# Routing chain of the next group moved earlier in the pipeline: evacuation order of the normalised activations, and slots of routing, top-two, gate reciprocal and gate transpose

A Trainium2 kernel in raw Bass, reviewed for correctness before it was run.

## The reference

~~~python
import numpy as np
import jax
import jax.numpy as jnp
def _softmax(x, axis=-1):
    return jax.nn.softmax(x, axis=axis)
def _gelu(x):
    return jax.nn.gelu(x, approximate=True)
def _silu(x):
    return jax.nn.silu(x)
def _sigmoid(x):
    return jax.nn.sigmoid(x)
def _layernorm(x, axis=-1, eps=1e-05):
    m = jnp.mean(x, axis=axis, keepdims=True)
    v = jnp.var(x, axis=axis, keepdims=True)
    return (x - m) / jnp.sqrt(v + eps)
def _scatter_add(tgt, idx, src, axis=0):
    return tgt.at[idx].add(src)
def _segment_sum(src, seg, n):
    return jax.ops.segment_sum(src, seg, n)
kernel_name = 'mk_adj_ffn_d1_adj_r2_cd444f'
def setup_inputs(seed: int=0):
    np.random.seed(seed)
    _w = jnp.asarray
    def _rec_inputs():
        import jax
        import jax.numpy as jnp
        _gk = jax.random.key(seed)
        x = 7.22e-05 + 1 * jax.random.normal(jax.random.fold_in(_gk, 1), (128, 128, 128), jnp.float32)
        _a = jax.random.bernoulli(jax.random.fold_in(_gk, 2), 0.125, (128, 128, 128))
        _a = jnp.logical_or(_a, jnp.swapaxes(_a, -1, -2))
        _a = jnp.logical_or(_a, jnp.eye(128, dtype=bool))
        _af = _a.astype(jnp.float32)
        _af = _af * jax.random.uniform(jax.random.fold_in(_gk, 3), (128, 128, 128), jnp.float32, 0.05, 1)
        adj = _af
        return (x, adj)
    x, adj = _rec_inputs()
    def _L0_gnn_setup():
        import jax, jax.numpy as jnp
        import numpy as np
        MIN_VALUE = 1e-10
        key = jax.random.key(seed)
        k1, k2, k3, k4, k5 = jax.random.split(key, 5)
        B, N, F, P = (32, 512, 128, 128)
        x = jax.random.normal(k1, (B, N, F), dtype=jnp.float32)
        adjacency_matrix = jax.random.uniform(k2, (B, N, N), dtype=jnp.float32)
        bound = 1.0 / np.sqrt(F)
        W = jax.random.uniform(k3, (P, F), minval=-bound, maxval=bound, dtype=jnp.float32)
        b = jax.random.uniform(k4, (P,), minval=-bound, maxval=bound, dtype=jnp.float32)
        alpha = jax.random.uniform(k5, (1,), dtype=jnp.float32)
        return {'x': x, 'adjacency_matrix': adjacency_matrix, 'W': W, 'b': b, 'alpha': alpha}
    _L0_gnn_all = _L0_gnn_setup()
    _L0_gnn_in = {k: v for k, v in _L0_gnn_all.items() if k in ('W', 'b', 'alpha')}
    del _L0_gnn_all
    def _L0_ffn_setup():
        import jax, jax.numpy as jnp
        import numpy as np
        E = 8
        K = 2
        D = 128
        H = 256
        DOUT = 128
        EPS = 1e-05
        key = jax.random.key(seed)
        ks = jax.random.split(key, 9)
        s = 0.02
        return {'x': jax.random.normal(ks[0], (4, 4096, D), jnp.float32), 'gamma': 1.0 + 0.05 * jax.random.normal(ks[1], (D,), jnp.float32), 'beta': 0.05 * jax.random.normal(ks[2], (D,), jnp.float32), 'Wr': 0.01 * jax.random.normal(ks[3], (D, E), jnp.float32), 'br': jnp.zeros((E,), jnp.float32), 'W1': s * jax.random.normal(ks[4], (E, D, H), jnp.float32), 'b1': s * jax.random.normal(ks[5], (E, H), jnp.float32), 'W2': s * jax.random.normal(ks[6], (E, H, DOUT), jnp.float32), 'b2': s * jax.random.normal(ks[7], (E, DOUT), jnp.float32)}
    _L0_ffn_all = _L0_ffn_setup()
    _L0_ffn_in = {k: v for k, v in _L0_ffn_all.items() if k in ('gamma', 'beta', 'Wr', 'br', 'W1', 'b1', 'W2', 'b2')}
    del _L0_ffn_all
    return {'x': x, 'adj': adj, 'L0_gnn_W': _L0_gnn_in['W'], 'L0_gnn_b': _L0_gnn_in['b'], 'L0_gnn_alpha': _L0_gnn_in['alpha'], 'L0_ffn_gamma': _L0_ffn_in['gamma'], 'L0_ffn_beta': _L0_ffn_in['beta'], 'L0_ffn_Wr': _L0_ffn_in['Wr'], 'L0_ffn_br': _L0_ffn_in['br'], 'L0_ffn_W1': _L0_ffn_in['W1'], 'L0_ffn_b1': _L0_ffn_in['b1'], 'L0_ffn_W2': _L0_ffn_in['W2'], 'L0_ffn_b2': _L0_ffn_in['b2']}
def reference(x, adj, L0_gnn_W, L0_gnn_b, L0_gnn_alpha, L0_ffn_gamma, L0_ffn_beta, L0_ffn_Wr, L0_ffn_br, L0_ffn_W1, L0_ffn_b1, L0_ffn_W2, L0_ffn_b2):
    import jax
    import jax.numpy as jnp
    def _L0_gnn_ref(x, adjacency_matrix, W, b, alpha):
        import jax, jax.numpy as jnp
        import numpy as np
        MIN_VALUE = 1e-10
        deg = adjacency_matrix.sum(axis=-1)
        deg = jnp.where(deg != 0, deg, 1.0)
        d_inv_sqrt = deg ** (-0.5)
        norm_adj = d_inv_sqrt[:, :, None] * adjacency_matrix * d_inv_sqrt[:, None, :]
        alpha_eff = jnp.maximum(alpha[0], MIN_VALUE)
        N = adjacency_matrix.shape[1]
        a_plus = norm_adj + alpha_eff * jnp.eye(N, dtype=adjacency_matrix.dtype)
        h = jnp.einsum('bnm,bmf->bnf', a_plus, x)
        return jnp.einsum('bnf,pf->bnp', h, W) + b
    def _L0_ffn_ref(x, gamma, beta, Wr, br, W1, b1, W2, b2):
        import jax, jax.numpy as jnp
        import numpy as np
        E = 8
        K = 2
        D = 128
        H = 256
        DOUT = 128
        EPS = 1e-05
        mu = jnp.mean(x, axis=-1, keepdims=True)
        var = jnp.mean(jnp.square(x - mu), axis=-1, keepdims=True)
        xn = (x - mu) * jax.lax.rsqrt(var + EPS) * gamma + beta
        logits = jnp.einsum('bsd,de->bse', xn, Wr) + br
        top_vals, top_idx = jax.lax.top_k(logits, K)
        w = jax.nn.softmax(top_vals, axis=-1)
        w_full = jnp.einsum('bsk,bske->bse', w, jax.nn.one_hot(top_idx, E, dtype=w.dtype))
        y = jnp.zeros(x.shape[:-1] + (DOUT,), x.dtype)
        for e in range(E):
            h = jax.nn.gelu(jnp.einsum('bsd,dh->bsh', xn, W1[e]) + b1[e], approximate=False)
            y_e = jnp.einsum('bsh,hd->bsd', h, W2[e]) + b2[e]
            y = y + y_e * w_full[..., e, None]
        return y
    x = x + _L0_gnn_ref(_layernorm(x, axis=-1), adj, L0_gnn_W, L0_gnn_b, L0_gnn_alpha)
    x = x + _L0_ffn_ref(_layernorm(x, axis=-1), L0_ffn_gamma, L0_ffn_beta, L0_ffn_Wr, L0_ffn_br, L0_ffn_W1, L0_ffn_b1, L0_ffn_W2, L0_ffn_b2)
    return x
_drawn_inputs = setup_inputs
def setup_inputs(seed=0):
    import zlib
    import numpy as np
    out = dict(_drawn_inputs(seed))
    spreads = {'L0_ffn_br': (0.0, 0.1)}
    factors = {'L0_ffn_gamma': 8.0,
     'L0_ffn_beta': 8.0,
     'L0_ffn_Wr': 3.323,
     'L0_ffn_b1': 8.0,
     'L0_ffn_b2': 4.177}
    for name, (base, spread) in spreads.items():
        noise = np.random.default_rng([zlib.crc32(name.encode()), seed]).standard_normal(out[name].shape)
        drawn = base * np.exp(spread * noise) if base else spread * noise
        out[name] = jnp.asarray(drawn.astype(out[name].dtype))
    for name, factor in factors.items():
        out[name] = (out[name] * factor).astype(out[name].dtype)
    return out
~~~

## The kernel before

This version passed the check below.

~~~python
import math
from contextlib import ExitStack
import concourse.bass as bass
from concourse import mybir
F32 = mybir.dt.float32
F32R = mybir.dt.float32r
U32 = mybir.dt.uint32
ALU = mybir.AluOpType
ACT = mybir.ActivationFunctionType
AX = mybir.AxisListType
P = 128
T = 4
N = T * P
EPS = 1e-5
MIN_ALPHA = 1e-10
def after(group, n):
    half, parity = group
    return half + (parity + n) // 2, (parity + n) % 2
def number(group):
    return 2 * group[0] + group[1]
def build(nc, x, adj, W, b, alpha, gamma, beta, Wr, br, W1, b1, W2, b2, out):
    G = x.shape[0] // T
    E = W1.shape[0]
    C = W1.shape[2] // P
    K = E * C
    ROWS = K + E + 2
    HB = 2 * C
    FULL = (2, 4, 6)
    SPLIT = [e for e in range(E) if e not in FULL]
    S = len(SPLIT)
    PAIR = 2
    def exists(group):
        half, parity = group
        return not isinstance(half, int) or 0 <= 2 * half + parity < G
    def count(per_group, group, k):
        return per_group * number(group) + k
    def split_count(group, e):
        return count(S, group, SPLIT.index(e) + 1)
    x_v = x.rearrange("(g t) n f -> g n t f", t=T)
    adj_v = adj.rearrange("(g t) n m -> g n t m", t=T)
    out_v = out.rearrange("(g t) n f -> g n t f", t=T)
    ctx = ExitStack()
    with ctx:
        def sb(name, shape, dt=F32):
            return ctx.enter_context(nc.sbuf_tensor(name, shape, dt))
        def ps(name, shape):
            return ctx.enter_context(nc.psum_tensor(name, shape, F32))
        def sem(name):
            return ctx.enter_context(nc.semaphore(name))
        gates_dram = nc.dram_tensor("gates_scratch", (2, E, T, P), F32, kind="Internal").ap()
        ident = sb("ident", [P, P])
        minus_half = sb("minus_half", [P, 2 * T])
        euler = sb("euler", [P, T])
        iota_e = sb("iota_e", [P, E])
        small_rows = sb("small_rows", [P, P])
        small_cols = sb("small_cols", [P, P])
        b1_col = small_cols[:, 0:K]
        b2_col = small_cols[:, K:K + E]
        gamma_col = small_cols[:, K + E:K + E + 1]
        beta_col = small_cols[:, K + E + 1:K + E + 2]
        W_sb = sb("W_sb", [P, P])
        WT = sb("WT", [P, P])
        bias_bc = sb("bias_bc", [P, P])
        br_bc = sb("br_bc", [P, E])
        alpha_bc = sb("alpha_bc", [P, 1])
        alpha_eff = sb("alpha_eff", [P, 1])
        Wr_sb = sb("Wr_sb", [P, E])
        w_raw = sb("w_raw", [P, K * P])
        W1_hi = sb("W1_hi", [P, K * P], F32R)
        W1_lo = sb("W1_lo", [P, K * P], F32R)
        W2_hi = sb("W2_hi", [P, K * P], F32R)
        W2_lo = sb("W2_lo", [P, K * P], F32R)
        xt = sb("xt", [P, 2, T, P])
        at = sb("at", [P, 2, T, P])
        x_stats = sb("x_stats", [P, T, 6])
        x_mv = sb("x_mv", [P, T, 2])
        neg_mean = sb("neg_mean", [P, T])
        deg = sb("deg", [P, T])
        pow_in = sb("pow_in", [P, 2 * T])
        pow_out = sb("pow_out", [P, 2, 2 * T])
        r_d = sb("r_d", [P, T])
        neg_mean_r_d = sb("neg_mean_r_d", [P, T])
        alpha_deg = sb("alpha_deg", [P, T])
        xs = sb("xs", [P, T, P])
        a2 = sb("a2", [P, T, P])
        a2T = sb("a2T", [P, N])
        hT = sb("hT", [P, N])
        xb = sb("xb", [P, T, P])
        x1 = sb("x1", [P, 2, T, P])
        x1_stats = sb("x1_stats", [P, T, 6])
        x1_mv = sb("x1_mv", [P, T, 2])
        var2 = sb("var2", [P, T])
        neg_mean2 = sb("neg_mean2", [P, T])
        s2 = sb("s2", [P, T])
        neg_mean_s2 = sb("neg_mean_s2", [P, T])
        xc = sb("xc", [P, T, P])
        xn = sb("xn", [P, N])
        x_hi = sb("x_hi", [P, 2, N], F32R)
        x_lo = sb("x_lo", [P, 2, N], F32R)
        logits = sb("logits", [P, T, E])
        top_v = sb("top_v", [P, T, 8])
        top_i = sb("top_i", [P, T, 8], U32)
        gap = sb("gap", [P, T])
        z = sb("z", [P, T])
        z1 = sb("z1", [P, T])
        g12 = sb("g12", [P, T, 2])
        hot = sb("hot", [P, T, 2, E])
        hot_g = sb("hot_g", [P, T, 2, E])
        gates = sb("gates", [P, P])
        gatesT = sb("gatesT", [P, P])
        gate_bc = sb("gate_bc", [P, 2, E, N])
        h32 = sb("h32", [P, 4, C, N])
        h_hi = sb("h_hi", [P, 4, C, N], F32R)
        h_lo = sb("h_lo", [P, 4, C, N], F32R)
        gated = sb("gated", [P, 2, N])
        acc = sb("acc", [P, 2, N])
        out_sb = sb("out_sb", [P, 2, T, P])
        ps_h = [ps(f"ps_h{k}", [P, N]) for k in range(HB)]
        ps_y = [ps(f"ps_y{k}", [P, N]) for k in range(2)]
        ps_a = ps("ps_a", [P, N])
        ps_b = ps("ps_b", [P, N])
        small_loaded = sem("small_loaded")
        w1_loaded, w2_loaded = sem("w1_loaded"), sem("w2_loaded")
        x_loaded = [sem(f"x_loaded{k}") for k in range(2)]
        adj_loaded = [sem(f"adj_loaded{k}") for k in range(2)]
        zeroed, ident_ready, consts_ready = sem("zeroed"), sem("ident_ready"), sem("consts_ready")
        setup_ps, setup_sb = sem("setup_ps"), sem("setup_sb")
        w_hi_done, w_split = sem("w_hi_done"), sem("w_split")
        alpha_ready = sem("alpha_ready")
        x_stats_ready, x_mv_ready = sem("x_stats_ready"), sem("x_mv_ready")
        deg_ready, pow_in_ready, pow_out_ready = sem("deg_ready"), sem("pow_in_ready"), sem("pow_out_ready")
        r_d_ready, scales_ready = sem("r_d_ready"), sem("scales_ready")
        xs_ready, a2_ready, xb_ready = sem("xs_ready"), sem("a2_ready"), sem("xb_ready")
        a2T_ps, a2T_ready = sem("a2T_ps"), sem("a2T_ready")
        hT_ps, hT_ready = sem("hT_ps"), sem("hT_ready")
        conv_ps, x1_ready = sem("conv_ps"), sem("x1_ready")
        x1_stats_ready, x1_mv_ready = sem("x1_stats_ready"), sem("x1_mv_ready")
        s2_scale_ready = sem("s2_scale_ready")
        var2_ready, s2_ready, xc_ready = sem("var2_ready"), sem("s2_ready"), sem("xc_ready")
        xcT_ps, xn_ready, x_hi_ready, x_lo_ready = sem("xcT_ps"), sem("xn_ready"), sem("x_hi_ready"), sem("x_lo_ready")
        logits_ps, logits_ready = sem("logits_ps"), sem("logits_ready")
        top_v_ready, top_ready = sem("top_v_ready"), sem("top_ready")
        z_ready, z1_ready, g1_ready, g2_ready = sem("z_ready"), sem("z1_ready"), sem("g1_ready"), sem("g2_ready")
        hot_ready, hot_g_ready, gates_ready = sem("hot_ready"), sem("hot_g_ready"), sem("gates_ready")
        gatesT_ps, gatesT_ready = sem("gatesT_ps"), sem("gatesT_ready")
        gates_stored = sem("gates_stored")
        gate_loaded = [sem(f"gate_loaded{k}") for k in range(E // PAIR)]
        hidden_ps, gelu_done = sem("hidden_ps"), sem("gelu_done")
        h_hi_ready, h_lo_ready = sem("h_hi_ready"), sem("h_lo_ready")
        y_ps, gated_ready, acc_ready = sem("y_ps"), sem("gated_ready"), sem("acc_ready")
        yT_ps, out_ready = sem("yT_ps"), sem("out_ready")
        stored = [sem(f"stored{k}") for k in range(2)]
        block = ctx.enter_context(nc.Block())
        def run(eng, start, body):
            start()
            body((0, 0))
            body((0, 1))
            with eng.Fori(1, G // 2 - 1) as half:
                body((half, 0))
                body((half, 1))
            body((G // 2 - 1, 0))
            body((G // 2 - 1, 1))
        @block.sync
        def _(sp):
            def load(g):
                p = g[1]
                if exists(after(g, -2)):
                    sp.wait_ge(xs_ready, count(1, after(g, -2), 1))
                    sp.wait_ge(a2_ready, count(1, after(g, -2), 1))
                    sp.wait_ge(xb_ready, count(1, after(g, -2), 1))
                sp.dma_start(xt[:, p], x_v[number(g)]).then_inc(x_loaded[p], 16)
                sp.dma_start(at[:, p], adj_v[number(g)]).then_inc(adj_loaded[p], 16)
            def spread_gates(g):
                p = g[1]
                sp.wait_ge(gatesT_ready, count(1, g, 1))
                if exists(after(g, -1)):
                    for k in range(E // PAIR):
                        sp.wait_ge(gate_loaded[k], count(16, after(g, -1), 16))
                sp.dma_start(gates_dram[p].rearrange("e t n -> t e n"), gatesT[0:T * E, :]).then_inc(gates_stored, 16)
                sp.wait_ge(gates_stored, count(16, g, 16))
                if exists(after(g, -2)):
                    sp.wait_ge(gated_ready, count(E, after(g, -2), E))
                for k in range(E // PAIR):
                    src = gates_dram[p, PAIR * k:PAIR * (k + 1)].rearrange("e t n -> (e t n)").partition_broadcast(P)
                    sp.dma_start(gate_bc[:, p, PAIR * k:PAIR * (k + 1), :].rearrange("p e n -> p (e n)"), src) \
                        .then_inc(gate_loaded[k], 16)
            def store(g):
                sp.wait_ge(out_ready, count(1, g, 1))
                sp.dma_start(out_v[number(g)], out_sb[:, g[1]]).then_inc(stored[g[1]], 16)
            def start():
                load((0, 0))
                sp.dma_start(W_sb[:, :], W).then_inc(small_loaded, 16)
                sp.dma_start(bias_bc[:, :], b.partition_broadcast(P)).then_inc(small_loaded, 16)
                sp.dma_start(br_bc[:, :], br.partition_broadcast(P)).then_inc(small_loaded, 16)
                sp.dma_start(alpha_bc[:, :], alpha.partition_broadcast(P)).then_inc(small_loaded, 16)
                sp.dma_start(Wr_sb[:, :], Wr).then_inc(small_loaded, 16)
                sp.wait_ge(zeroed, 1)
                sp.dma_start(small_rows[0:K, :], b1.rearrange("e (c p) -> (e c) p", p=P)).then_inc(small_loaded, 16)
                sp.dma_start(small_rows[K:K + E, :], b2).then_inc(small_loaded, 16)
                sp.dma_start(small_rows[K + E:K + E + 1, :], gamma.partition_broadcast(1)).then_inc(small_loaded, 16)
                sp.dma_start(small_rows[K + E + 1:ROWS, :], beta.partition_broadcast(1)).then_inc(small_loaded, 16)
                sp.dma_start(w_raw[:, :].rearrange("p (e h) -> p e h", e=E),
                             W1.rearrange("e d h -> d e h")).then_inc(w1_loaded, 16)
                load((0, 1))
                sp.wait_ge(w_split, 1)
                sp.dma_start(w_raw[:, :].rearrange("p (k o) -> p k o", o=P),
                             W2.rearrange("e (c p) o -> p (e c) o", p=P)).then_inc(w2_loaded, 16)
                spread_gates((0, 0))
            def body(g):
                if exists(after(g, 2)):
                    load(after(g, 2))
                if exists(after(g, -1)):
                    store(after(g, -1))
                if exists(after(g, 1)):
                    spread_gates(after(g, 1))
            run(sp, start, body)
            store((G // 2 - 1, 1))
            for p in range(2):
                sp.wait_ge(stored[p], 16 * (G // 2))
        SMALL_LOADS = 9 * 16
        @block.gpsimd
        def _(pool):
            def degree_pow(g):
                pool.wait_ge(pow_in_ready, count(1, g, 1))
                if exists(after(g, -2)):
                    pool.wait_ge(x1_ready, count(1, after(g, -2), 1))
                nc.gpsimd.tensor_tensor(pow_out[:, g[1], :], pow_in[:, :], minus_half[:, :], ALU.pow) \
                    .then_inc(pow_out_ready, 1)
                if exists(after(g, -1)):
                    pool.wait_ge(xs_ready, count(1, after(g, -1), 1))
                    pool.wait_ge(a2_ready, count(1, after(g, -1), 1))
                pool.wait_ge(pow_out_ready, count(1, g, 1))
                nc.gpsimd.tensor_tensor(r_d[:, :], pow_out[:, g[1], 0:T], pow_out[:, g[1], T:2 * T], ALU.mult) \
                    .then_inc(r_d_ready, 1)
                nc.gpsimd.tensor_scalar(alpha_deg[:, :], pow_in[:, T:2 * T], alpha_eff[:, 0:1], None, ALU.mult)
                pool.wait_ge(r_d_ready, count(1, g, 1))
                nc.gpsimd.tensor_tensor(neg_mean_r_d[:, :], r_d[:, :], neg_mean[:, :], ALU.mult) \
                    .then_inc(scales_ready, 1)
            def add_bias(g):
                pool.wait_ge(x_loaded[g[1]], 16 * g[0] + 16)
                if exists(after(g, -1)):
                    pool.wait_ge(x1_ready, count(1, after(g, -1), 1))
                nc.gpsimd.tensor_tensor(xb[:, :, :], xt[:, g[1]], bias_bc[:, None, :].broadcast_to([P, T, P]), ALU.add) \
                    .then_inc(xb_ready, 1)
            def norm_pow(g):
                if exists(after(g, -1)):
                    pool.wait_ge(xc_ready, count(1, after(g, -1), 1))
                pool.wait_ge(var2_ready, count(1, g, 1))
                nc.gpsimd.tensor_tensor(s2[:, :], var2[:, :], minus_half[:, 0:T], ALU.pow).then_inc(s2_ready, 1)
                pool.wait_ge(s2_ready, count(1, g, 1))
                nc.gpsimd.tensor_tensor(neg_mean_s2[:, :], s2[:, :], neg_mean2[:, :], ALU.mult) \
                    .then_inc(s2_scale_ready, 1)
            def gate(g):
                pool.wait_ge(top_ready, count(1, g, 1))
                nc.gpsimd.tensor_tensor(z[:, :], euler[:, :], gap[:, :], ALU.pow).then_inc(z_ready, 1)
                pool.wait_ge(consts_ready, 1)
                pool.wait_ge(z_ready, count(1, g, 1))
                nc.gpsimd.tensor_scalar(z1[:, :], z[:, :], 1.0, None, ALU.add).then_inc(z1_ready, 1)
                pool.wait_ge(g1_ready, count(1, g, 1))
                nc.gpsimd.tensor_tensor(g12[:, :, 1], g12[:, :, 0], z[:, :], ALU.mult).then_inc(g2_ready, 1)
                pool.wait_ge(hot_ready, count(1, g, 1))
                pool.wait_ge(g2_ready, count(1, g, 1))
                nc.gpsimd.tensor_tensor(hot_g[:, :, :, :], hot[:, :, :, :],
                                        g12[:, :, :, None].broadcast_to([P, T, 2, E]), ALU.mult).then_inc(hot_g_ready, 1)
                if exists(after(g, -1)):
                    pool.wait_ge(gatesT_ps, count(1, after(g, -1), 1))
                pool.wait_ge(hot_g_ready, count(1, g, 1))
                nc.gpsimd.tensor_tensor(gates[:, 0:T * E].rearrange("p (t e) -> p t e", e=E), hot_g[:, :, 0, :],
                                        hot_g[:, :, 1, :], ALU.add).then_inc(gates_ready, 1)
            def start():
                nc.gpsimd.memset(ident[:, :], 0.0).then_inc(ident_ready, 1)
                nc.gpsimd.memset(small_rows[:, :], 0.0).then_inc(zeroed, 1)
                nc.gpsimd.memset(gates[:, :], 0.0)
                nc.gpsimd.memset(minus_half[:, :], -0.5)
                nc.gpsimd.memset(euler[:, :], math.e)
                nc.gpsimd.iota(iota_e[:, :], [[1, E]], base=0, channel_multiplier=0,
                               allow_small_or_imprecise_dtypes=True).then_inc(consts_ready, 1)
                pool.wait_ge(ident_ready, 1)
                nc.gpsimd.affine_select(out=ident[:, :], in_=ident[:, :], compare_op=ALU.not_equal, fill=1.0,
                                        base=0, pattern=[[-1, P]], channel_multiplier=1).then_inc(ident_ready, 1)
                pool.wait_ge(small_loaded, SMALL_LOADS)
                nc.gpsimd.tensor_scalar(alpha_eff[:, :], alpha_bc[:, :], MIN_ALPHA, None, ALU.max).then_inc(alpha_ready, 1)
                pool.wait_ge(alpha_ready, 1)
                pool.wait_ge(consts_ready, 1)
                degree_pow((0, 0))
                add_bias((0, 0))
                norm_pow((0, 0))
                degree_pow((0, 1))
                gate((0, 0))
                add_bias((0, 1))
            def body(g):
                if exists(after(g, 1)):
                    norm_pow(after(g, 1))
                if exists(after(g, 2)):
                    degree_pow(after(g, 2))
                if exists(after(g, 1)):
                    gate(after(g, 1))
                if exists(after(g, 2)):
                    add_bias(after(g, 2))
            run(pool, start, body)
        @block.scalar
        def _(act):
            def hidden(g, e):
                if e >= 4 or exists(after(g, -1)):
                    act.wait_ge(y_ps, count(E, g, e - 3))
                for c in range(C):
                    k = C * e + c
                    act.wait_ge(hidden_ps, count(K, g, k + 1))
                    nc.scalar.activation(h32[:, e % 4, c, :], ps_h[k % HB][:, :], ACT.Gelu, bias=b1_col[:, k:k + 1]) \
                        .then_inc(gelu_done, 1)
                if e in SPLIT:
                    act.wait_ge(gelu_done, count(K, g, C * (e + 1)))
                    nc.scalar.activation(h_hi[:, e % 4], h32[:, e % 4], ACT.Copy).then_inc(h_hi_ready, 1)
            def scale_x(g):
                act.wait_ge(scales_ready, count(1, g, 1))
                if exists(after(g, -1)):
                    act.wait_ge(hT_ps, count(1, after(g, -1), 1))
                for t in range(T):
                    last = nc.scalar.activation(xs[:, t, :], xt[:, g[1], t, :], ACT.Identity,
                                                bias=neg_mean_r_d[:, t:t + 1], scale=r_d[:, t:t + 1])
                last.then_inc(xs_ready, 1)
            def scale_x1(g):
                act.wait_ge(s2_scale_ready, count(1, g, 1))
                if exists(after(g, -1)):
                    act.wait_ge(xcT_ps, count(1, after(g, -1), 1))
                for t in range(T):
                    last = nc.scalar.activation(xc[:, t, :], x1[:, g[1], t, :], ACT.Identity,
                                                bias=neg_mean_s2[:, t:t + 1], scale=s2[:, t:t + 1])
                last.then_inc(xc_ready, 1)
            def evacuate_a2T(g):
                act.wait_ge(a2T_ps, count(1, g, 1))
                if exists(after(g, -1)):
                    act.wait_ge(hT_ps, count(1, after(g, -1), 1))
                nc.scalar.activation(a2T[:, :], ps_b[:, :], ACT.Copy).then_inc(a2T_ready, 1)
            def evacuate_hT(g):
                act.wait_ge(hT_ps, count(1, g, 1))
                if exists(after(g, -1)):
                    act.wait_ge(conv_ps, count(1, after(g, -1), 1))
                nc.scalar.activation(hT[:, :], ps_b[:, :], ACT.Copy).then_inc(hT_ready, 1)
            def scale_xn(g):
                act.wait_ge(xcT_ps, count(1, g, 1))
                if exists(after(g, -1)):
                    act.wait_ge(logits_ps, count(1, after(g, -1), 1))
                    act.wait_ge(x_lo_ready, count(1, after(g, -1), 1))
                if exists(after(g, -2)):
                    act.wait_ge(hidden_ps, count(K, after(g, -2), K))
                nc.scalar.activation(x_hi[:, g[1], :], ps_a[:, :], ACT.Identity, bias=beta_col, scale=gamma_col) \
                    .then_inc(x_hi_ready, 1)
                nc.scalar.activation(xn[:, :], ps_a[:, :], ACT.Identity, bias=beta_col, scale=gamma_col) \
                    .then_inc(xn_ready, 1)
            def evacuate_gatesT(g):
                act.wait_ge(gatesT_ps, count(1, g, 1))
                if exists(after(g, -1)):
                    act.wait_ge(gates_stored, count(16, after(g, -1), 16))
                nc.scalar.activation(gatesT[:, :], ps_a[:, 0:P], ACT.Copy).then_inc(gatesT_ready, 1)
            def start():
                act.wait_ge(setup_ps, 1)
                nc.scalar.activation(small_cols[:, :], ps_a[:, 0:P], ACT.Copy)
                nc.scalar.activation(WT[:, :], ps_a[:, P:2 * P], ACT.Copy).then_inc(setup_sb, 1)
                act.wait_ge(setup_sb, 1)
                scale_x((0, 0))
                evacuate_a2T((0, 0))
                evacuate_hT((0, 0))
                scale_x1((0, 0))
                scale_xn((0, 0))
                evacuate_gatesT((0, 0))
                scale_x((0, 1))
                evacuate_a2T((0, 1))
                hidden((0, 0), 0)
                hidden((0, 0), 1)
            def body(g):
                steps = {0: evacuate_hT, 2: scale_x1, 4: scale_xn, 7: evacuate_gatesT}
                for s in range(E):
                    if s + 2 < E:
                        hidden(g, s + 2)
                    elif exists(after(g, 1)):
                        hidden(after(g, 1), s + 2 - E)
                    if s in steps and exists(after(g, 1)):
                        steps[s](after(g, 1))
                    if s == 5 and exists(after(g, 2)):
                        scale_x(after(g, 2))
                    if s == 7 and exists(after(g, 2)):
                        evacuate_a2T(after(g, 2))
            run(act, start, body)
        @block.vector
        def _(dve):
            def split_weights(loaded, n, hi, lo):
                dve.wait_ge(loaded, 16)
                nc.vector.tensor_copy(hi[:, :], w_raw[:, :]).then_inc(w_hi_done, 1)
                dve.wait_ge(w_hi_done, n)
                nc.vector.tensor_tensor(lo[:, :], w_raw[:, :], hi[:, :].bitcast(F32), ALU.subtract).then_inc(w_split, 1)
            def front_stats(g):
                p = g[1]
                dve.wait_ge(x_loaded[p], 16 * g[0] + 16)
                for t in range(T):
                    last = nc.vector.bn_stats(x_stats[:, t, :], xt[:, p, t, :])
                last.then_inc(x_stats_ready, 1)
                dve.wait_ge(adj_loaded[p], 16 * g[0] + 16)
                dve.wait_ge(x_stats_ready, count(1, g, 1))
                nc.vector.reduce_sum(deg[:, :], at[:, p], AX.X).then_inc(deg_ready, 1)
                for t in range(T):
                    last = nc.vector.bn_aggr(x_mv[:, t, :], x_stats[:, t, :])
                last.then_inc(x_mv_ready, 1)
                dve.wait_ge(deg_ready, count(1, g, 1))
                if exists(after(g, -1)):
                    dve.wait_ge(scales_ready, count(1, after(g, -1), 1))
                nc.vector.scalar_tensor_tensor(pow_in[:, T:2 * T], deg[:, :], 0.0, deg[:, :], ALU.is_equal, ALU.add)
                dve.wait_ge(x_mv_ready, count(1, g, 1))
                nc.vector.tensor_scalar(neg_mean[:, :], x_mv[:, :, 0], -1.0, None, ALU.mult)
                nc.vector.tensor_scalar(pow_in[:, 0:T], x_mv[:, :, 1], EPS, None, ALU.add).then_inc(pow_in_ready, 1)
            def front_scale(g):
                p = g[1]
                dve.wait_ge(scales_ready, count(1, g, 1))
                if exists(after(g, -1)):
                    dve.wait_ge(a2T_ps, count(1, after(g, -1), 1))
                for t in range(T):
                    last = nc.vector.scalar_tensor_tensor(a2[:, t, :], ident[:, :], alpha_deg[:, t:t + 1],
                                                          at[:, p, t, :], ALU.mult, ALU.add)
                last.then_inc(a2_ready, 1)
            def residual(g):
                p = g[1]
                dve.wait_ge(xb_ready, count(1, g, 1))
                if exists(after(g, -2)):
                    dve.wait_ge(out_ready, count(1, after(g, -2), 1))
                dve.wait_ge(conv_ps, count(1, g, 1))
                for t in range(T):
                    last = nc.vector.scalar_tensor_tensor(x1[:, p, t, :], ps_b[:, t * P:(t + 1) * P],
                                                          pow_out[:, p, T + t:T + t + 1], xb[:, t, :],
                                                          ALU.mult, ALU.add)
                last.then_inc(x1_ready, 1)
                dve.wait_ge(x1_ready, count(1, g, 1))
                for t in range(T):
                    last = nc.vector.bn_stats(x1_stats[:, t, :], x1[:, p, t, :])
                last.then_inc(x1_stats_ready, 1)
                dve.wait_ge(ident_ready, 2)
                dve.wait_ge(x1_stats_ready, count(1, g, 1))
                for t in range(T):
                    last = nc.vector.bn_aggr(x1_mv[:, t, :], x1_stats[:, t, :])
                last.then_inc(x1_mv_ready, 1)
                dve.wait_ge(x1_mv_ready, count(1, g, 1))
                if exists(after(g, -1)):
                    dve.wait_ge(s2_scale_ready, count(1, after(g, -1), 1))
                nc.vector.tensor_scalar(neg_mean2[:, :], x1_mv[:, :, 0], -1.0, None, ALU.mult)
                nc.vector.tensor_scalar(var2[:, :], x1_mv[:, :, 1], 1.0 + EPS, EPS * EPS, ALU.mult, ALU.add) \
                    .then_inc(var2_ready, 1)
            def split_x(g):
                dve.wait_ge(x_hi_ready, count(1, g, 1))
                dve.wait_ge(xn_ready, count(1, g, 1))
                if exists(after(g, -2)):
                    dve.wait_ge(hidden_ps, count(K, after(g, -2), K))
                nc.vector.tensor_tensor(x_lo[:, g[1], :], xn[:, :], x_hi[:, g[1], :].bitcast(F32), ALU.subtract) \
                    .then_inc(x_lo_ready, 1)
            def top_two(g):
                dve.wait_ge(logits_ps, count(1, g, 1))
                nc.vector.tensor_tensor(logits[:, :, :], ps_b[:, 0:T * E].rearrange("p (t e) -> p t e", e=E),
                                        br_bc[:, None, :].broadcast_to([P, T, E]), ALU.add).then_inc(logits_ready, 1)
                dve.wait_ge(ident_ready, 2)
                dve.wait_ge(logits_ready, count(1, g, 1))
                if exists(after(g, -1)):
                    dve.wait_ge(z_ready, count(1, after(g, -1), 1))
                for t in range(T):
                    last = nc.vector.max(top_v[:, t, :], logits[:, t, :])
                last.then_inc(top_v_ready, 1)
                dve.wait_ge(top_v_ready, count(1, g, 1))
                nc.vector.tensor_tensor(gap[:, :], top_v[:, :, 1], top_v[:, :, 0], ALU.subtract)
                for t in range(T):
                    last = nc.vector.max_index(top_i[:, t, :], top_v[:, t, :], logits[:, t, :])
                last.then_inc(top_ready, 1)
                dve.wait_ge(top_ready, count(1, g, 1))
                if exists(after(g, -1)):
                    dve.wait_ge(hot_g_ready, count(1, after(g, -1), 1))
                nc.vector.tensor_tensor(hot[:, :, :, :], iota_e[:, None, None, :].broadcast_to([P, T, 2, E]),
                                        top_i[:, :, 0:2, None].broadcast_to([P, T, 2, E]), ALU.is_equal) \
                    .then_inc(hot_ready, 1)
            def gate_reciprocal(g):
                dve.wait_ge(z1_ready, count(1, g, 1))
                if exists(after(g, -1)):
                    dve.wait_ge(hot_g_ready, count(1, after(g, -1), 1))
                nc.vector.reciprocal(g12[:, :, 0], z1[:, :]).then_inc(g1_ready, 1)
            def split_h(g, e):
                dve.wait_ge(h_hi_ready, split_count(g, e))
                if e >= 4 or exists(after(g, -1)):
                    dve.wait_ge(y_ps, count(E, g, e - 3))
                nc.vector.tensor_tensor(h_lo[:, e % 4], h32[:, e % 4], h_hi[:, e % 4].bitcast(F32), ALU.subtract) \
                    .then_inc(h_lo_ready, 1)
            def gate_y(g, e):
                dve.wait_ge(y_ps, count(E, g, e + 1))
                if e % PAIR == 0:
                    dve.wait_ge(gate_loaded[e // PAIR], count(16, g, 16))
                if e == 0:
                    to = acc[:, g[1], :]
                    if exists(after(g, -2)):
                        dve.wait_ge(yT_ps, count(1, after(g, -2), 1))
                else:
                    to = gated[:, e % 2, :]
                    if e > 2 or exists(after(g, -1)):
                        dve.wait_ge(acc_ready, count(E - 1, g, max(e - 2, 0)))
                nc.vector.scalar_tensor_tensor(to, ps_y[e % 2][:, :], b2_col[:, e:e + 1], gate_bc[:, g[1], e, :],
                                               ALU.add, ALU.mult).then_inc(gated_ready, 1)
            def accumulate(g, e):
                dve.wait_ge(gated_ready, count(E, g, e + 1))
                if e > 1:
                    dve.wait_ge(acc_ready, count(E - 1, g, e - 1))
                nc.vector.tensor_tensor(acc[:, g[1], :], acc[:, g[1], :], gated[:, e % 2, :], ALU.add) \
                    .then_inc(acc_ready, 1)
            def finish(g):
                dve.wait_ge(yT_ps, count(1, g, 1))
                if exists(after(g, -2)):
                    dve.wait_ge(stored[g[1]], 16 * g[0])
                nc.vector.tensor_tensor(out_sb[:, g[1]], ps_a[:, :].rearrange("p (t f) -> p t f", t=T), x1[:, g[1]],
                                        ALU.add).then_inc(out_ready, 1)
            def start():
                dve.wait_ge(ident_ready, 2)
                dve.wait_ge(consts_ready, 1)
                front_stats((0, 0))
                front_scale((0, 0))
                split_weights(w1_loaded, 1, W1_hi, W1_lo)
                residual((0, 0))
                front_stats((0, 1))
                dve.wait_ge(small_loaded, SMALL_LOADS)
                split_x((0, 0))
                front_scale((0, 1))
                top_two((0, 0))
                gate_reciprocal((0, 0))
                split_weights(w2_loaded, 2, W2_hi, W2_lo)
                dve.wait_ge(setup_sb, 1)
                if 0 in SPLIT:
                    split_h((0, 0), 0)
            def body(g):
                before, nxt = after(g, -1), after(g, 1)
                for s in range(E):
                    last_g, last_e = (g, s - 1) if s else (before, E - 1)
                    next_g, next_e = (g, s + 1) if s + 1 < E else (nxt, 0)
                    if exists(last_g):
                        gate_y(last_g, last_e)
                    if exists(next_g) and next_e in SPLIT:
                        split_h(next_g, next_e)
                    if s == 1 and exists(before):
                        finish(before)
                    if s == 1 and exists(nxt):
                        residual(nxt)
                    if s == 3 and exists(after(g, 2)):
                        front_stats(after(g, 2))
                    if s == 5 and exists(nxt):
                        top_two(nxt)
                    if exists(last_g) and last_e > 0:
                        accumulate(last_g, last_e)
                    if s == 4 and exists(nxt):
                        split_x(nxt)
                    if s == 6 and exists(nxt):
                        gate_reciprocal(nxt)
                    if s == 5 and exists(after(g, 2)):
                        front_scale(after(g, 2))
            run(dve, start, body)
            last = (G // 2 - 1, 1)
            gate_y(last, E - 1)
            accumulate(last, E - 1)
            finish(last)
        @block.tensor
        def _(pe):
            def layer1(g, e):
                p = g[1]
                if e == 0:
                    pe.wait_ge(x_hi_ready, count(1, g, 1))
                    pe.wait_ge(x_lo_ready, count(1, g, 1))
                for c in range(C):
                    k = C * e + c
                    if k >= HB or exists(after(g, -1)):
                        pe.wait_ge(gelu_done, count(K, g, k - HB + 1))
                    w = slice(k * P, (k + 1) * P)
                    bank = ps_h[k % HB][:, :]
                    nc.tensor.matmul(bank, W1_hi[:, w], x_hi[:, p, :], start=True, stop=False)
                    nc.tensor.matmul(bank, W1_hi[:, w], x_lo[:, p, :], start=False, stop=False)
                    nc.tensor.matmul(bank, W1_lo[:, w], x_hi[:, p, :], start=False, stop=True).then_inc(hidden_ps, 1)
            def layer2(g, e):
                bank = ps_y[e % 2][:, :]
                w = [slice(k * P, (k + 1) * P) for k in range(C * e, C * (e + 1))]
                if e >= 2 or exists(after(g, -1)):
                    pe.wait_ge(gated_ready, count(E, g, e - 1))
                if e in FULL:
                    pe.wait_ge(gelu_done, count(K, g, C * (e + 1)))
                    for c in range(C):
                        last = nc.tensor.matmul(bank, w_raw[:, w[c]], h32[:, e % 4, c, :], start=(c == 0),
                                                stop=(c == C - 1))
                else:
                    pe.wait_ge(h_hi_ready, split_count(g, e))
                    for c in range(C):
                        nc.tensor.matmul(bank, W2_hi[:, w[c]], h_hi[:, e % 4, c, :], start=(c == 0), stop=False)
                        nc.tensor.matmul(bank, W2_lo[:, w[c]], h_hi[:, e % 4, c, :], start=False, stop=False)
                    pe.wait_ge(h_lo_ready, split_count(g, e))
                    for c in range(C):
                        last = nc.tensor.matmul(bank, W2_hi[:, w[c]], h_lo[:, e % 4, c, :], start=False,
                                                stop=(c == C - 1))
                last.then_inc(y_ps, 1)
            def transpose_a2(g):
                pe.wait_ge(a2_ready, count(1, g, 1))
                if exists(after(g, -1)):
                    pe.wait_ge(logits_ready, count(1, after(g, -1), 1))
                for t in range(T):
                    last = nc.tensor.transpose(ps_b[:, t * P:(t + 1) * P], a2[:, t, :], ident[:, :])
                last.then_inc(a2T_ps, 1)
            def convolve(g):
                pe.wait_ge(xs_ready, count(1, g, 1))
                pe.wait_ge(a2T_ready, count(1, g, 1))
                for t in range(T):
                    c = slice(t * P, (t + 1) * P)
                    last = nc.tensor.matmul(ps_b[:, c], xs[:, t, :], a2T[:, c], start=True, stop=True)
                last.then_inc(hT_ps, 1)
            def project(g):
                pe.wait_ge(hT_ready, count(1, g, 1))
                for t in range(T):
                    c = slice(t * P, (t + 1) * P)
                    last = nc.tensor.matmul(ps_b[:, c], hT[:, c], WT[:, :], start=True, stop=True)
                last.then_inc(conv_ps, 1)
            def transpose_xc(g):
                pe.wait_ge(xc_ready, count(1, g, 1))
                for t in range(T):
                    last = nc.tensor.transpose(ps_a[:, t * P:(t + 1) * P], xc[:, t, :], ident[:, :])
                last.then_inc(xcT_ps, 1)
            def route(g):
                pe.wait_ge(xn_ready, count(1, g, 1))
                pe.wait_ge(x1_ready, count(1, g, 1))
                for t in range(T):
                    last = nc.tensor.matmul(ps_b[:, t * E:(t + 1) * E], xn[:, t * P:(t + 1) * P], Wr_sb[:, :],
                                            start=True, stop=True)
                last.then_inc(logits_ps, 1)
            def transpose_gates(g):
                pe.wait_ge(gates_ready, count(1, g, 1))
                pe.wait_ge(xn_ready, count(1, g, 1))
                nc.tensor.transpose(ps_a[:, 0:P], gates[:, :], ident[:, :]).then_inc(gatesT_ps, 1)
            def transpose_y(g):
                pe.wait_ge(acc_ready, count(E - 1, g, E - 1))
                if exists(after(g, 1)):
                    pe.wait_ge(gatesT_ready, count(1, after(g, 1), 1))
                else:
                    pe.wait_ge(out_ready, count(1, after(g, -1), 1))
                for t in range(T):
                    c = slice(t * P, (t + 1) * P)
                    last = nc.tensor.transpose(ps_a[:, c], acc[:, g[1], c], ident[:, :])
                last.then_inc(yT_ps, 1)
            def start():
                pe.wait_ge(ident_ready, 2)
                pe.wait_ge(small_loaded, SMALL_LOADS)
                nc.tensor.transpose(ps_a[:, 0:P], small_rows[:, :], ident[:, :])
                nc.tensor.transpose(ps_a[:, P:2 * P], W_sb[:, :], ident[:, :]).then_inc(setup_ps, 1)
                pe.wait_ge(setup_sb, 1)
                transpose_a2((0, 0))
                convolve((0, 0))
                project((0, 0))
                transpose_xc((0, 0))
                route((0, 0))
                transpose_gates((0, 0))
                transpose_a2((0, 1))
                pe.wait_ge(w_split, 1)
                layer1((0, 0), 0)
                layer1((0, 0), 1)
                pe.wait_ge(w_split, 2)
            def body(g):
                before, nxt = after(g, -1), after(g, 1)
                for s in range(E):
                    if s + 2 < E:
                        layer1(g, s + 2)
                    elif exists(nxt):
                        layer1(nxt, s + 2 - E)
                    if s == 1 and exists(nxt):
                        project(nxt)
                    if s == 7 and exists(nxt):
                        transpose_gates(nxt)
                    layer2(g, s)
                    steps = {0: convolve, 3: transpose_xc, 4: route}
                    if s in steps and exists(nxt):
                        steps[s](nxt)
                    if s == 0 and exists(before):
                        transpose_y(before)
                    if s == 7 and exists(after(g, 2)):
                        transpose_a2(after(g, 2))
            run(pe, start, body)
            transpose_y((G // 2 - 1, 1))
_INS = ['x', 'adj', 'L0_gnn_W', 'L0_gnn_b', 'L0_gnn_alpha', 'L0_ffn_gamma', 'L0_ffn_beta', 'L0_ffn_Wr', 'L0_ffn_br',
        'L0_ffn_W1', 'L0_ffn_b1', 'L0_ffn_W2', 'L0_ffn_b2']
def kernel(**inputs):
    import numpy as _np
    import concourse.bacc as _bacc
    from concourse import mybir as _mybir
    from concourse.bass_utils import run_bass_kernel_spmd as _run
    nc = _bacc.Bacc("TRN2", target_bir_lowering=False, num_devices=1)
    arrays, args = {}, []
    for name in _INS:
        a = _np.ascontiguousarray(inputs[name])
        arrays[f"in_{name}_dram"] = a
        args.append(nc.dram_tensor(f"in_{name}_dram", a.shape, _mybir.dt.from_np(a.dtype), kind="ExternalInput").ap())
    shape = inputs['x'].shape
    args.append(nc.dram_tensor("out_0_dram", shape, _mybir.dt.float32, kind="ExternalOutput").ap())
    build(nc, *args)
    r = _run(nc, [arrays], core_ids=[0])
    return r.results[0]["out_0_dram"]
~~~

## The change

The change shortens the path from the second layer norm to the gate broadcast for the next group. The Scalar engine writes `xn` before `x_hi` and does so ahead of `hidden(g, 6)`, so the router matmul can be issued before `layer2(g, 4)`. The Vector engine then takes the top two and the reciprocal one slot sooner, and the gate transpose and its evacuation move from slot 7 to slot 6. Since `x_hi` is now the last read of `ps_a` in that step, the gate transpose waits on `x_hi_ready`.

~~~diff
--- before.py
+++ after.py
@@ -343,12 +343,12 @@
                     act.wait_ge(logits_ps, count(1, after(g, -1), 1))
                     act.wait_ge(x_lo_ready, count(1, after(g, -1), 1))
                 if exists(after(g, -2)):
                     act.wait_ge(hidden_ps, count(K, after(g, -2), K))
+                nc.scalar.activation(xn[:, :], ps_a[:, :], ACT.Identity, bias=beta_col, scale=gamma_col) \
+                    .then_inc(xn_ready, 1)
                 nc.scalar.activation(x_hi[:, g[1], :], ps_a[:, :], ACT.Identity, bias=beta_col, scale=gamma_col) \
                     .then_inc(x_hi_ready, 1)
-                nc.scalar.activation(xn[:, :], ps_a[:, :], ACT.Identity, bias=beta_col, scale=gamma_col) \
-                    .then_inc(xn_ready, 1)
             def evacuate_gatesT(g):
                 act.wait_ge(gatesT_ps, count(1, g, 1))
                 if exists(after(g, -1)):
                     act.wait_ge(gates_stored, count(16, after(g, -1), 16))
@@ -368,10 +368,12 @@
                 evacuate_a2T((0, 1))
                 hidden((0, 0), 0)
                 hidden((0, 0), 1)
             def body(g):
-                steps = {0: evacuate_hT, 2: scale_x1, 4: scale_xn, 7: evacuate_gatesT}
+                steps = {0: evacuate_hT, 2: scale_x1, 6: evacuate_gatesT}
                 for s in range(E):
+                    if s == 4 and exists(after(g, 1)):
+                        scale_xn(after(g, 1))
                     if s + 2 < E:
                         hidden(g, s + 2)
                     elif exists(after(g, 1)):
                         hidden(after(g, 1), s + 2 - E)
@@ -532,24 +534,24 @@
                     last_g, last_e = (g, s - 1) if s else (before, E - 1)
                     next_g, next_e = (g, s + 1) if s + 1 < E else (nxt, 0)
                     if exists(last_g):
                         gate_y(last_g, last_e)
+                    if s == 4 and exists(nxt):
+                        top_two(nxt)
+                    if s == 5 and exists(nxt):
+                        gate_reciprocal(nxt)
                     if exists(next_g) and next_e in SPLIT:
                         split_h(next_g, next_e)
                     if s == 1 and exists(before):
                         finish(before)
                     if s == 1 and exists(nxt):
                         residual(nxt)
                     if s == 3 and exists(after(g, 2)):
                         front_stats(after(g, 2))
-                    if s == 5 and exists(nxt):
-                        top_two(nxt)
+                    if s == 4 and exists(nxt):
+                        split_x(nxt)
                     if exists(last_g) and last_e > 0:
                         accumulate(last_g, last_e)
-                    if s == 4 and exists(nxt):
-                        split_x(nxt)
-                    if s == 6 and exists(nxt):
-                        gate_reciprocal(nxt)
                     if s == 5 and exists(after(g, 2)):
                         front_scale(after(g, 2))
             run(dve, start, body)
             last = (G // 2 - 1, 1)
@@ -625,9 +627,9 @@
                                             start=True, stop=True)
                 last.then_inc(logits_ps, 1)
             def transpose_gates(g):
                 pe.wait_ge(gates_ready, count(1, g, 1))
-                pe.wait_ge(xn_ready, count(1, g, 1))
+                pe.wait_ge(x_hi_ready, count(1, g, 1))
                 nc.tensor.transpose(ps_a[:, 0:P], gates[:, :], ident[:, :]).then_inc(gatesT_ps, 1)
             def transpose_y(g):
                 pe.wait_ge(acc_ready, count(E - 1, g, E - 1))
                 if exists(after(g, 1)):
@@ -663,12 +665,12 @@
                     elif exists(nxt):
                         layer1(nxt, s + 2 - E)
                     if s == 1 and exists(nxt):
                         project(nxt)
-                    if s == 7 and exists(nxt):
-                        transpose_gates(nxt)
+                    if s == 4 and exists(nxt):
+                        route(nxt)
                     layer2(g, s)
-                    steps = {0: convolve, 3: transpose_xc, 4: route}
+                    steps = {0: convolve, 3: transpose_xc, 6: transpose_gates}
                     if s in steps and exists(nxt):
                         steps[s](nxt)
                     if s == 0 and exists(before):
                         transpose_y(before)
~~~

## The check

The check is the build for the chip, then a run in the instruction-level simulator with its race detector on. The run must end, and the outputs must be finite and agree with the reference within bounds. The ways it can end:

A. it passes
B. a data race: two accesses to the same memory (SBUF, PSUM or DRAM) that nothing orders, a PSUM bank conflict among them
C. a semaphore race: a wait that different increments can meet, or an increment or clear that is not ordered with a wait and can change what the wait sees
D. deadlock or hang: instructions wait on each other for ever, whether the build finds the cycle, the simulator stops, or the run times out
E. NaN or inf turns up in an output or on the way
F. wrong values: finite, but they differ from the reference by more than the check allows
G. a read of memory that was never written or still holds another tile's data, or an access out of bounds
H. the build refuses the kernel: no space, an operand or instruction that the hardware rules do not allow, or a check of the builder such as low-precision accumulation
I. the chip stops the program with an error

## The review, before the run

Write g for the group of the current `body`, with E = 8, K = 16 and G = 32. `SPLIT` is experts 0, 1, 3, 5, 7.

**Bank `ps_a`, the place that deserves the least trust.** The writers in turn are `transpose_xc(g+1)`, `transpose_gates(g+1)` and `transpose_y(g)`.
- `scale_xn` now reads the bank for `xn` first and `x_hi` second. `transpose_gates` waits `x_hi_ready, count(1, g, 1)`, the later read. The `xn` read is also covered, because `route(g+1)` waited `xn_ready` earlier on the tensor queue, in `start` too.
- `transpose_y` waits `gatesT_ready` of the following group, so the gate evacuation has finished.
- `finish(g-1)` is ordered before `transpose_xc(g+1)`. `residual(g+1)` waits `out_ready` of g-1, then the chain runs through `var2_ready`, `s2_scale_ready` and `xc_ready`.

**Bank `ps_b`.** `route(g+1)` waits `x1_ready`, so the reads in `residual(g+1)` are over. `top_two` waits `logits_ps`. `transpose_a2(g+2)` in slot 7 waits `logits_ready`. Moving `route` ahead of `layer2(g, 4)` adds no user of this bank.

**Deadlock around slot 4.**
- Tensor queue: `layer1(g,6)` needs gelus 9 and 10 of g, from `hidden(g,4)` in slot 2. `route(g+1)` then needs `xn_ready`.
- Scalar queue: `scale_xn(g+1)` follows `hidden(g,5)`, which needs `layer1(g,5)` from tensor slot 3. It also needs `xcT_ps`, from the end of tensor slot 3. It does not need `hidden(g,6)`.
- Tensor slot 3: `layer2(g,3)` needs `gate_y(g,1)` and `split_h(g,3)`, both in Vector slot 2.
- Vector queue: `gate_y(g,3)` needs `layer2(g,3)`. `top_two` needs `route`. `split_h(g,5)` needs `hidden(g,5)`, which precedes `scale_xn`. `split_x` needs `x_hi_ready`. Nothing there waits on `layer2(g,4)` or later.
- `layer2(g,4)` needs `gate_y(g,2)`, from Vector slot 3. `layer2(g,5)` needs `split_h(g,5)`, behind `top_two`, whose producer `route` is already issued.

**Slots 5 and 6.** `gate_reciprocal(g+1)` waits `z1_ready`. The pool reaches that after `degree_pow(g+2)`, which needs `front_stats(g+2)` from Vector slot 3, and after `top_ready` from slot 4. `transpose_gates(g+1)` follows `layer2(g,6)`, which needs `gate_y(g,4)` and `hidden(g,6)`. The scalar queue reaches `evacuate_gatesT` after `hidden(g+1,0)`, whose `layer1(g+1,0)` is queued ahead of the transpose. `layer1(g+1,0)` needs gelus 13 and 14 of g, from `hidden(g,6)`, plus `x_lo_ready` from Vector slot 4. No cycle.

**Buffers used again.**
- `xn`: the next write waits `logits_ps` and `x_lo_ready` of the previous group, before both activations.
- `x_hi[p]` and `x_lo[p]`: the waits on `hidden_ps` at K of the group two back precede both writes.
- `gap`, `top_v`: guarded by `z_ready`. `hot` and `g12[:, :, 0]`: guarded by `hot_g_ready`. The waits moved with their functions.
- `gates`: rewritten after `gatesT_ps`. `gatesT`: rewritten after `gates_stored`.
- `h32`, `h_lo`, `gated` and `acc` keep their waits. `gate_y(g,4)` waits two accumulations, and `accumulate(g,2)` is still in slot 3.

**Counts.** Each moved function still runs once per group, and each semaphore keeps one incrementing engine. `xn_ready` and `x_hi_ready` each rise by one per group, matching `count(1, g, 1)`.

**Ends.** `start` calls the same functions in the same order. For g = 31 every moved call is guarded by `exists(nxt)` or `exists(after(g, 1))`. The final `transpose_y` waits `out_ready` of group 30.

**SP queue.** `spread_gates(g+1)` still waits `gatesT_ready`, the earlier gate loads, and `gated_ready` of group g-1.

**Numerics and rules.** `xn`, `x_hi` and `x_lo` come from the same expressions. No shape, dtype, allocation or operand changes.

Chances: A 0.94, B 0.02, C 0.01, D 0.015, E 0.002, F 0.005, G 0.003, H 0.003, I 0.002.
Forecast: A.

## The result

The version passed the check.

## Which parts matter

Each of these was run through the same check:

- the change without its part at lines 347 to 350 (from `nc.scalar.activation(x_hi[:, g[1], :], ps_a[:, :], ACT.Identity, bias=`) of the kernel before: passed the check
- the change without its part at lines 372 to 374 (from `steps = {0: evacuate_hT, 2: scale_x1, 4: scale_xn, 7: evacuate_gatesT}`) of the kernel before: passed the check
- the change without its part at lines 629 to 629 (from `pe.wait_ge(xn_ready, count(1, g, 1))`) of the kernel before: passed the check

## Why

**Bank `ps_a`, both reads in `scale_xn`.** The Scalar engine reads the bank twice, first for `xn` and then for `x_hi`. `transpose_gates` overwrites it afterwards.

- The `xn` read is ordered by the tensor queue itself. `route` runs `pe.wait_ge(xn_ready, count(1, g, 1))` and stands ahead of `transpose_gates` for the same group, in `start` and in `body`.
- The `x_hi` read is ordered by the new `pe.wait_ge(x_hi_ready, count(1, g, 1))`, and not only by that. In `body` slot 6, `layer1(nxt, 0)` waits for `x_hi_ready` earlier on the same queue.
- There is a second cover on the Vector queue. `split_x` waits for `x_hi_ready` ahead of `gate_reciprocal`, and `gates_ready` depends on `g1_ready`. This also covers `start`, where `transpose_gates((0, 0))` precedes `layer1((0, 0), 0)`.

Two runs agree with this reading. With the wait left at `xn_ready` and `x_hi` read last, the check passed. With the old order of the two activations and the wait on `x_hi_ready`, now the earlier read, it passed too. So the check still passes when either part is left out alone.

A small slip would remove the spare cover in `start`. If the wait were on `xn_ready` and `split_x((0, 0))` stood after `gate_reciprocal((0, 0))`, nothing would order the first `x_hi` read against the transpose's write (not run).

**Slot 4, across three queues.** On the Vector queue `top_two(nxt)` now stands before `split_h(g, 5)`. On the tensor queue `route(nxt)` stands before `layer2(g, 4)`, hence before `layer2(g, 5)`, which waits for `h_lo_ready` from `split_h(g, 5)`. `route` needs `xn_ready`, which needs `transpose_xc(nxt)` from tensor slot 3 and `hidden(g, 5)`. None of these needs `layer2(g, 4)` or later.

The slip here would be `route` after `layer2(g, 5)`. The tensor queue would hold `layer2(g, 5)` first and `route` second, and the Vector queue `top_two` first and `split_h(g, 5)` second. Each head would then wait for the other queue's second entry (not run).

**Slot 6.** `gates_ready` for the next group needs `gate_reciprocal`, which follows `gate_y(g, 4)` and so needs `layer2(g, 4)`. `transpose_gates` stands after `layer2(g, 6)`, so its producer is free. Placed before `layer2(g, 4)`, it would block that matmul while `gate_reciprocal` waited behind `gate_y(g, 4)` (not run).

**Scalar queue.** The run with the old slots for `scale_xn` and `evacuate_gatesT` passed. There `scale_xn` follows `hidden(g, 6)`, whose matmuls, `layer1(g, 6)`, stand before `route` on the tensor queue. `evacuate_gatesT` follows `hidden(g+1, 1)`, whose `layer1` is issued after the transpose but does not depend on its evacuation. The later `transpose_y(g)` still waits for `gatesT_ready`.

**Bank `ps_b`.** `route` waits for `x1_ready`, and `transpose_a2(g+2)` waits for `logits_ready`. Both lines are unchanged.

**Values and counts.** The two activations keep their operands and scale. Each moved function still runs once per group, so `count(1, g, 1)` still matches.

**Not settled.** No run left out the moves on the Vector queue, or those of `route` and `transpose_gates`. Which of the covering orders the race detector relied on is not shown. No timing is printed, so any gain in speed is open.

## On a chip

The page "PSUM — Partial Sum Buffer" of the Trainium skill says that two engines on one bank and quadrant at the same time raise an error and can corrupt data; the code's waits order the accesses to `ps_a` and `ps_b`, but no run on a chip is shown. Nothing shown tells whether the chip's Gelu tables and float32r products stay within the bounds, or whether the new order is faster.

## The review in hindsight

The forecast was right. Two steps decided it. The first was the remark on `ps_a`: "The `xn` read is also covered, because `route(g+1)` waited `xn_ready` earlier on the tensor queue". The run that kept the old order of the two activations passed, in line with this. The second was the slot 4 trace, which found that the producers of `route(g+1)` need nothing from `layer2(g,4)` onwards.

One step was right but could have gone further. For the `x_hi` read the review cited only the new wait on `x_hi_ready`. It named no other order there, though its own slot 6 paragraph says that `layer1(g+1,0)` is queued ahead of the transpose, and that matmul waits for `x_hi_ready`. The Vector order of `split_x` before `gate_reciprocal` is a further cover. The run with the old wait on `xn_ready` passed, so the place it trusted least had more protection than it counted.

## What to carry to other kernels

When two reads of one PSUM bank change order, check that the next writer is ordered after both reads, through its own wait, an earlier wait on the same queue, or a chain through another engine. A wait can be correct and still be redundant, as the orders traced above show and the run with the old wait on `xn_ready` bears out; look in the prologue as well, where the covering order can differ from the loop. When a consumer moves ahead of other work in one in-order queue, check that its producer does not stand behind something that needs that work.
